# A change to a kernel

A Trainium2 kernel in Tile for eight cores. Each change is traced through the code before it is run; then its result is given, and at the end why.

## The inputs

From the reference program:

~~~python
kernel_name = 'mk_flamingo_gated_d1_seqx_r2_031799'
~~~

The reference program's inputs, by name, type and shape, before any split over the cores:

~~~text
x: bfloat16 [4, 1024, 512]
ctx_1024: bfloat16 [4, 1024, 512]
g_xattn: bfloat16 [1]
g_ffn: bfloat16 [1]
L0_xattn_Wq: bfloat16 [512, 512]
L0_xattn_bq: bfloat16 [512]
L0_xattn_Wk: bfloat16 [512, 512]
L0_xattn_bk: bfloat16 [512]
L0_xattn_Wv: bfloat16 [512, 512]
L0_xattn_bv: bfloat16 [512]
L0_xattn_Wo: bfloat16 [512, 512]
L0_xattn_bo: bfloat16 [512]
L0_ffn_router_w: bfloat16 [16, 512]
L0_ffn_router_b: bfloat16 [16]
L0_ffn_w1: bfloat16 [16, 512, 2048]
L0_ffn_b1: bfloat16 [16, 2048]
L0_ffn_w2: bfloat16 [16, 2048, 512]
L0_ffn_b2: bfloat16 [16, 512]
~~~

## The kernel

This version passes the check below. Parts that the changes do not touch are left out, as marked.

~~~python
import numpy as np
import ml_dtypes
from concourse.libnrt import PhysicalAddress
from concourse.replica_groups import get_dma_mask_from_physical, logical_to_physical_core_id
import concourse.bass as bass
from concourse import mybir
from concourse.kernels.custom_comms.mesh import tile_mesh_allgather_device, tile_mesh_alltoall_device
F32 = mybir.dt.float32
BF16 = mybir.dt.bfloat16
I32 = mybir.dt.int32
U32 = mybir.dt.uint32
ALU = mybir.AluOpType
ACT = mybir.ActivationFunctionType
AX = mybir.AxisListType
GROUPS = [list(range(8))]
P = 128
D = 512
NT = 4096
TPC = 512
TT = 4
E = 16
CAP = 640
NB = CAP // P
SA = 256
SB = CAP - SA
DFF = 2048
FC = DFF // P
SC = 32.0 ** -0.5
def input_shard_spec():
    return {
        "L0_ffn_w1": (("core_a", "core_b", "hbm"), None, None),
        "L0_ffn_b1": (("core_a", "core_b", "hbm"), None),
# ... lines 33 to 47 stand in the diff
        for h in range(6):
            c[r * 6 + h, 420 + h] = 1.0
    tok = np.zeros((8 * 128, TT, 2), np.float32)
    for r in range(8):
        for t in range(TT):
            ids = (t // 2) * 2048 + r * 256 + (t % 2) * 128 + np.arange(128)
            tok[r * 128:(r + 1) * 128, t, 0] = ids // 16 * 16
            tok[r * 128:(r + 1) * 128, t, 1] = ids % 16
    msk = np.zeros((8, 2, 8, 128), np.float32)
# ... lines 57 to 59 left out
def kernel(tc, ins, outs):
# ... lines 61 to 67 left out
    pid = nc.partition_id()
    with tc.tile_pool(name="flg", bufs=1) as flg:
        fl = flg.tile([1, 1], I32, name="fl")
        with tc.manual_schedule():
            bad = fast_body(tc, nc, ins, x_d, ctx_d, out_d, pid, fl)
        with tc.If(bad > 0):
            safe_body(tc, nc, ins, x_d, ctx_d, out_d, pid)
def fast_body(tc, nc, ins, x_d, ctx_d, out_d, pid, fl):
    cc_np, tok_np, msk_np = const_tables()
    c_d = nc.inline_tensor(cc_np)
    b_d = nc.inline_tensor(np.concatenate([np.eye(128), np.triu(np.ones((128, 128)), 1)], 1).astype(ml_dtypes.bfloat16))
    tok_d = nc.inline_tensor(tok_np)
    msk_d = nc.inline_tensor(msk_np)
    V_, G_, S_, T_ = nc.vector, nc.gpsimd, nc.scalar, nc.tensor
    with (
        tc.tile_pool(name="cst", bufs=1) as cst,
        tc.tile_pool(name="wts", bufs=1) as wts,
        tc.tile_pool(name="act", bufs=1) as act,
        tc.tile_pool(name="wrk", bufs=2) as wrk,
        tc.tile_pool(name="drm", bufs=1, space=bass.MemoryType.DRAM) as drm,
    ):
        NYA, NYB = 4096, 6144
        x2m = drm.tile([2, 256, D], BF16, name="x2m")
        x2a = drm.tile([NT, D], BF16, name="x2a")
        ymA = drm.tile([2, SA, D], BF16, name="ymA")
        ymB = drm.tile([6, P, D], BF16, name="ymB")
        ya = drm.tile([NYA + NYB, D], BF16, name="ya")
        cntR = act.tile([16, E + 1], F32, name="cntR")
        Tas = [act.tile([48, P], F32, name=f"Ta{h}") for h in range(2)]
        AR = [act.tile([P, 2, 256], BF16, name=f"AR{h}") for h in range(2)]
        AO = [act.tile([P, 2, 256], BF16, name=f"AO{h}") for h in range(2)]
        shared = [AR[0][:], AR[1][:], x2a[:], ya[:], cntR[:], Tas[0][:], Tas[1][:]]
        st1_cm = tc.tile_pool(name="st1", bufs=1)
        st1 = st1_cm.__enter__()
        def pool(name, bufs, **kw):
            cm = tc.tile_pool(name=name, bufs=bufs, **kw)
            return cm, cm.__enter__()
        PS = dict(space=bass.MemoryType.PSUM, reuse_waits="tile")
        psS_cm, psS = pool("psS", 2, **PS)
        psA_cm, psA = pool("psA", 1, **PS)
        psM_cm, psM0 = pool("psM", 3, **PS)
        cur = {"m": psM0}
        def misc(shape, dt):
            return cur["m"].tile(shape, dt, name="mps")
        sem_i = [0]
        def send(dst, src, **kw):
            cc = cur["cc"]
            sem = cc.sems[sem_i[0]]
            sem_i[0] += 1
            inc = cc.remote_dma_broadcast_einops(dst, src, remote_sem=sem, **kw)
            cc.wait_inc(sem, inc, acquire=[dst])
        hp = pid % 2
        hc = hp * 256
        pair = (pid // 2) * 1024
        own, oth = pid * TPC, pair + 512 - hp * 512
        x_sb = st1.tile([P, 8, D], BF16, name="x_sb")
        cf = cst.tile([P, CW], F32, name="cf")
        ctxT = st1.tile([P, 4, 1024], BF16, name="ctxT")
        raw = {n: st1.tile([P, 2, D], BF16, name="raw" + n) for n in ("Wk", "Wq")}
        WT = {n: st1.tile([P, 4, 256], BF16, name="T_" + n) for n in ("Wk", "Wq", "Wv")}
        WT["Wo"] = act.tile([P, 4, D], BF16, name="T_Wo")
        cb = cst.tile([P, 2 * P], BF16, name="cb")
        def load_x(eng, blk):
            r0 = (own if blk % 2 else oth) + (blk // 2) * 256
            eng.dma_start(out=x_sb[:, 2 * blk:2 * blk + 2, :], in_=x_d[bass.ds(r0, 256), :].rearrange("(t p) d -> p t d", p=P))
        load_x(S_, 0)
        S_.dma_start(out=cb[:], in_=b_d[:, :])
        for n in ("Wk", "Wq"):
            S_.dma_start(out=raw[n][:, 0, :], in_=ins["L0_xattn_" + n][bass.ds(hc, P), :])
        for c in range(4):
            nc.sync.dma_start_transpose(out=ctxT[:, c, :], in_=ctx_d[bass.ds(pair, 1024), c * P:(c + 1) * P])
        for c in range(4):
            nc.sync.dma_start_transpose(out=WT["Wv"][:, c, :], in_=ins["L0_xattn_Wv"][bass.ds(hc, 256), c * P:(c + 1) * P])
        for n in ("Wk", "Wq"):
            nc.sync.dma_start(out=raw[n][:, 1, :], in_=ins["L0_xattn_" + n][bass.ds(hc + P, P), :])
        for c in range(4):
            nc.sync.dma_start_transpose(out=WT["Wo"][:, c, :], in_=ins["L0_xattn_Wo"][:, bass.ds((hc if c < 2 else 256 - hc) + (c % 2) * P, P)])
        load_x(nc.sync, 2)
        load_x(nc.sync, 3)
        nc.sync.dma_start(out=cf[:], in_=c_d[:, :])
        brows = cst.tile([36, P], BF16, name="brows")
        G_.dma_start(out=brows[0:2, :], in_=ins["L0_xattn_bq"][bass.ds(hc, 256)].rearrange("(a p) -> a p", p=P))
        G_.dma_start(out=brows[2:4, :], in_=ins["L0_xattn_bk"][bass.ds(hc, 256)].rearrange("(a p) -> a p", p=P))
        G_.dma_start(out=brows[4:36, :], in_=ins["L0_ffn_b1"].rearrange("e (a p) -> (e a) p", p=P))
        gg = cst.tile([P, 2], BF16, name="gg")
        G_.dma_start(out=gg[:, 0:1], in_=ins["g_xattn"].unsqueeze(0).to_broadcast([P, 1]))
        G_.dma_start(out=gg[:, 1:2], in_=ins["g_ffn"].unsqueeze(0).to_broadcast([P, 1]))
        bvb = cst.tile([P, 256], BF16, name="bvb")
        G_.dma_start(out=bvb[:], in_=ins["L0_xattn_bv"][bass.ds(hc, 256)].unsqueeze(0).to_broadcast([P, 256]))
        load_x(G_, 1)
        bob = cst.tile([P, D], BF16, name="bob")
        rbb = cst.tile([P, E], BF16, name="rbb")
        rw = cst.tile([E, D], BF16, name="rw")
        b2b = cst.tile([P, 2, D], BF16, name="b2b")
        tokf = cst.tile([P, TT, 2], F32, name="tokf")
        mskf = cst.tile([16, P], F32, name="mskf")
        w1s = wts.tile([P, 2, 4, DFF], BF16, name="w1s")
# ... lines 165 to 171 stand in the diff
        ones_f = cst.tile([P, 1], F32, name="ones_f")
        V_.memset(ones_f[:], 1.0)
        eb = cst.tile([P, 2], F32, name="eb")
        V_.memset(eb[:], 2.718281828459045)
        mhalf = cst.tile([P, 2], F32, name="mhalf")
        V_.memset(mhalf[:], -0.5)
        tg = cst.tile([P, 2], F32, name="tg")
        bobt = st1.tile([P, D], F32, name="bobt")
        def tg_init():
            S_.activation(out=tg[:], in_=gg[:], func=ACT.Tanh)
            G_.tensor_scalar(out=bobt[:], in0=bob[:], scalar1=tg[:, 0:1], scalar2=None, op0=ALU.mult)
        def transpose_g(n, g, evac):
            ps = misc([P, 4, P], BF16)
            for c in range(4):
                T_.transpose(ps[:, c, :], raw[n][:, g, c * P:(c + 1) * P], ident)
            evac(out=WT[n][:, :, g * P:(g + 1) * P], in_=ps[:])
        bcol = cst.tile([P, 36], F32, name="bcol")
        rwT = cst.tile([P, 4, E], BF16, name="rwT")
        xnT = st1.tile([P, 4, 1024], BF16, name="xnT")
        xr = act.tile([P, TT, D], F32, name="xr")
        QT = st1.tile([P, 2, 1024], BF16, name="QT")
        KT = st1.tile([P, 2, 1024], BF16, name="KT")
        V = st1.tile([P, 8, 256], BF16, name="V")
        AT = act.tile([P, 2, TPC], BF16, name="AT")
        def ln1_stats(h):
            mv = wrk.tile([P, 2, 2], F32, name="mv")
            for i in range(2):
                st = wrk.tile([P, 6], F32, name="bnst", bufs=4)
                V_.bn_stats(out=st[:], in_=x_sb[:, 2 * h + i, :])
                V_.bn_aggr(out=mv[:, i, :], in_=st[:])
            ve = wrk.tile([P, 2], F32, name="ve")
            V_.tensor_scalar(out=ve[:], in0=mv[:, :, 1], scalar1=1e-5, scalar2=None, op0=ALU.add)
            rs = wrk.tile([P, 2], F32, name="rs")
            G_.tensor_tensor(out=rs[:], in0=ve[:], in1=mhalf[:], op=ALU.pow)
            return mv, rs
        def ln1_apply(h, mv, rs, i):
            t = 2 * h + i
            xn = st1.tile([P, D], BF16, name="xn", bufs=4)
            (G_ if h > 1 else V_).tensor_scalar(out=xn[:], in0=x_sb[:, t, :], scalar1=mv[:, i, 0:1], scalar2=rs[:, i:i + 1], op0=ALU.subtract, op1=ALU.mult)
            return xn
        def xn_transpose(t, xn, evac):
            ps = misc([P, 4, P], BF16)
            for c in range(4):
                T_.transpose(ps[:, c, :], xn[:, c * P:(c + 1) * P], ident)
            evac(out=xnT[:, :, t * P:(t + 1) * P], in_=ps[:])
        def k_proj(g, h, ps=None):
            ps = misc([P, 512], F32)
            for c in range(4):
                T_.matmul(ps[:], lhsT=WT["Wk"][:, c, g * P:(g + 1) * P], rhs=ctxT[:, c, h * 512:(h + 1) * 512], start=(c == 0), stop=(c == 3))
            V_.tensor_scalar(out=KT[:, g, h * 512:(h + 1) * 512], in0=ps[:], scalar1=bcol[:, 2 + g:3 + g], scalar2=None, op0=ALU.add)
        def q_proj(g, h):
            ps = misc([P, 256], F32)
            for c in range(4):
                T_.matmul(ps[:], lhsT=WT["Wq"][:, c, g * P:(g + 1) * P], rhs=xnT[:, c, h * 256:(h + 1) * 256], start=(c == 0), stop=(c == 3))
            V_.tensor_scalar(out=QT[:, g, h * 256:(h + 1) * 256], in0=ps[:], scalar1=bcol[:, g:g + 1], scalar2=None, op0=ALU.add)
        def v_proj(kt):
            ps = misc([P, 256], F32)
            for c in range(4):
                T_.matmul(ps[:], lhsT=ctxT[:, c, kt * P:(kt + 1) * P], rhs=WT["Wv"][:, c, :], start=(c == 0), stop=(c == 3))
# ... lines 231 to 233 left out
        wide = ones[:].unsqueeze(1).to_broadcast([P, 4, P])
        def keep_busy(n):
            ps = misc([P, 4, P], F32)
            for _ in range(n):
                T_.matmul(ps[:], lhsT=ones[:], rhs=wide, start=True, stop=True)
# ... lines 239 to 247 left out
        bps = misc([P, 36], BF16)
        T_.transpose(bps[:], brows[:], ident[0:36, 0:36])
        V_.tensor_copy(out=bcol[:], in_=bps[:])
        k_proj(0, 0)
        q_proj(0, 0)
        G_.dma_start(out=bob[:], in_=ins["L0_xattn_bo"].unsqueeze(0).to_broadcast([P, D]))
        G_.dma_start(out=rbb[:], in_=ins["L0_ffn_router_b"].unsqueeze(0).to_broadcast([P, E]))
        G_.dma_start(out=rw[:], in_=ins["L0_ffn_router_w"])
        G_.dma_start(out=b2b[:], in_=ins["L0_ffn_b2"].unsqueeze(0).to_broadcast([P, 2, D]))
        G_.dma_start(out=tokf[:].rearrange("p t v -> p (t v)"), in_=tok_d[bass.ds(pid * 128, 128), :])
        G_.dma_start(out=mskf[:], in_=msk_d[bass.ds(pid * 16, 16), :])
# ... lines 259 to 266 left out
        ext = act.tile([P, 2, 2, 256], F32, name="ext")
        def guard(h):
            lim = wrk.tile([P, 2], F32, name="lim")
            V_.tensor_reduce(out=lim[:], in_=ext[:, h], axis=AX.X, op=ALU.add)
            ok = wrk.tile([P, 1], F32, name="ok")
            V_.tensor_scalar(out=ok[:], in0=lim[:, 1:2], scalar1=1e25, scalar2=None, op0=ALU.is_le)
            V_.scalar_tensor_tensor(out=M[:, 2 * h:2 * h + 2, E], in0=lim[:, 0:1].to_broadcast([P, 2]), scalar=1e30, in1=ok[:].to_broadcast([P, 2]), op0=ALU.is_le, op1=ALU.mult)
# ... lines 274 to 282 stand in the diff
            V_.scalar_tensor_tensor(out=nb[:], in0=nt[:, 0, 0:E], scalar=float(CAP), in1=na[:], op0=ALU.min, op1=ALU.subtract)
# ... lines 284 to 290 stand in the diff
            return u // 16, (i % 2 if u < 16 else i // 2), (i // 2 if u < 16 else i % 2), u % 4
        def scores(u, j):
            h, qb, g, kp = unit(u)
            sp = psS.tile([P, 2, 2, 256], F32, name="sps")
            for k in range(2):
                kt = 2 * kp + k
                for i in range(2):
# ... lines 298 to 304 stand in the diff
            h, qb, g, kp = unit(u)
            if kp == 0:
                acc[0] = psA.tile([P, 2, 256], F32, name="acc")
            a = acc[0]
            pt = pts.pop(u)
            for k in range(2):
                kt = 2 * kp + k
                for hd in range(4):
                    T_.matmul(a[32 * hd:32 * hd + 32, 0, :], lhsT=V[:, kt, (4 * g + hd) * 32:(4 * g + hd) * 32 + 32], rhs=pt[hd // 2][:, hd % 2, k, :],
                              start=(kt == 0), stop=(kt == 7), skip_group_check=True)
                for hd in range(4):
                    T_.matmul(a[32 * hd:32 * hd + 32, 1, :], lhsT=ones[:, 0:32], rhs=pt[hd // 2][:, hd % 2, k, :],
                              start=False, stop=(kt == 7), skip_group_check=True)
            if kp == 3:
                ac = st1.tile([P, 2, 256], F32, name="ac", bufs=2)
                V_.tensor_copy(out=ac[:], in_=a[:])
                def norm(ac=ac, g=g, h=h, i=(u // 4) % 4, dst=(AT[:, g, h * 256:(h + 1) * 256] if qb else AO[h][:, g, :])):
                    r = st1.tile([P, 256], F32, name="rsm", bufs=2)
                    V_.reciprocal(out=r[:], in_=ac[:, 1, :])
                    (V_ if i == 3 else G_).tensor_tensor(out=dst, in0=ac[:, 0, :], in1=r[:], op=ALU.mult)
                    for m, v in ((0, ac[:, 1, :]), (1, r[:])):
                        if i == 0:
                            G_.tensor_copy(out=ext[:, h, m, :], in_=v)
                        else:
                            (V_ if i == 3 else G_).tensor_tensor(out=ext[:, h, m, :], in0=ext[:, h, m, :], in1=v, op=ALU.add)
# ... lines 330 to 336 stand in the diff
        M = act.tile([P, TT, E + 1], BF16, name="M")
        Mc = act.tile([P, 3, E], BF16, name="Mc")
        x2fs = {}
        x2Ts = {}
        def o_proj(t):
            ps = misc([P, 512], F32)
            for g in range(4):
                src = AT[:, g, t * P:(t + 1) * P] if g < 2 else AR[t // 2][:, g - 2, (t % 2) * P:(t % 2 + 1) * P]
                T_.matmul(ps[:], lhsT=src, rhs=WT["Wo"][:, g, :], start=(g == 0), stop=(g == 3))
            V_.scalar_tensor_tensor(out=xr[:, t, :], in0=ps[:], scalar=tg[:, 0:1], in1=xr[:, t, :], op0=ALU.mult, op1=ALU.add)
            st = wrk.tile([P, 6], F32, name="bnst", bufs=4)
            V_.bn_stats(out=st[:], in_=xr[:, t, :])
            mv = wrk.tile([P, 2], F32, name="mv2")
            V_.bn_aggr(out=mv[:], in_=st[:])
            ve = wrk.tile([P, 1], F32, name="ve2")
            V_.tensor_scalar(out=ve[:], in0=mv[:, 1:2], scalar1=1e-5, scalar2=None, op0=ALU.add)
            rs = wrk.tile([P, 1], F32, name="rs2")
            G_.tensor_tensor(out=rs[:], in0=ve[:], in1=mhalf[:, 0:1], op=ALU.pow)
            return mv, rs
        def ln2_apply(t, mv, rs):
            x2f = wrk.tile([P, D], F32, name="x2f")
            V_.tensor_scalar(out=x2f[:], in0=xr[:, t, :], scalar1=mv[:, 0:1], scalar2=rs[:], op0=ALU.subtract, op1=ALU.mult)
            x2h = wrk.tile([P, 2, D], BF16, name="x2h")
            V_.tensor_copy(out=x2h[:, 0, :], in_=x2f[:])
            nc.sync.dma_start(out=x2m[t // 2, (t % 2) * P:(t % 2 + 1) * P, :], in_=x2h[:, 0, :])
            V_.tensor_tensor(out=x2h[:, 1, :], in0=x2f[:], in1=x2h[:, 0, :], op=ALU.subtract)
            x2fs[t] = x2h
        def x2_transpose(t):
            tp = misc([P, 8, P], BF16)
            for c in range(8):
                T_.transpose(tp[:, c, :], x2fs[t][:, c // 4, (c % 4) * P:(c % 4 + 1) * P], ident)
            x2T = wrk.tile([P, 8, P], BF16, name="x2T")
            V_.tensor_copy(out=x2T[:], in_=tp[:])
            x2Ts[t] = x2T
        def router(h):
            lp = misc([P, 2, E], F32)
            for i in range(2):
                for c in range(8):
                    T_.matmul(lp[:, i, :], lhsT=x2Ts[2 * h + i][:, c, :], rhs=rwT[:, c % 4, :], start=(i == 0 and c == 0), stop=(c == 7), skip_group_check=True)
            lg = wrk.tile([P, 2, E], F32, name="lg")
            V_.tensor_tensor(out=lg[:], in0=lp[:], in1=rbb[:].unsqueeze(1).to_broadcast([P, 2, E]), op=ALU.add)
            idxu = wrk.tile([P, 2, 8], U32, name="idxu")
# ... lines 379 to 382 left out
            V_.tensor_tensor(out=oh[:, hs], in0=iota[:, 0:E].unsqueeze(1).unsqueeze(1).to_broadcast([P, 2, 2, E]),
                             in1=idxf[:, hs, :].unsqueeze(3).to_broadcast([P, 2, 2, E]), op=ALU.is_equal)
            V_.tensor_tensor(out=M[:, hs, 0:E], in0=oh[:, hs, 0, :], in1=oh[:, hs, 1, :], op=ALU.add)
            if h == 0:
                G_.tensor_copy(out=Mc[:, 0, :], in_=M[:, 0, 0:E])
                G_.tensor_tensor(out=Mc[:, 1, :], in0=M[:, 0, 0:E], in1=M[:, 1, 0:E], op=ALU.add)
            else:
                G_.tensor_tensor(out=Mc[:, 2, :], in0=Mc[:, 1, :], in1=M[:, 2, 0:E], op=ALU.add)
        def x2_send(h):
            send(x2a[h * 2048:(h + 1) * 2048, :].flatten(), x2m[h].flatten(), repeat="R c -> S (R c)")
        def counts(h):
            cps = misc([1, E + 1], F32)
            for i in range(2):
                T_.matmul(cps[:], lhsT=ones[:, 0:1], rhs=M[:, 2 * h + i, :], start=(i == 0), stop=(i == 1))
            cnt = wrk.tile([1, E + 1], F32, name="cnt")
            V_.tensor_copy(out=cnt[:], in_=cps[:])
            send(cntR[8 * h:8 * h + 8, :], cnt[:], repeat="R p c -> S (R p) c")
        aA = act.tile([P, TT, 2], F32, name="aA")
        isA = act.tile([P, TT, 2], F32, name="isA")
        tmpA = act.tile([P, TT, 2, E], F32, name="tmpA")
        def pos_a():
            pp = misc([P, 2, E], F32)
# ... lines 405 to 415 left out
            hi = wrk.tile([P, 2, 2], F32, name="hia")
# ... lines 417 to 419 left out
        def table_oh(hi, lo, nt, nh):
# ... lines 421 to 428 left out
            for v in range(2):
                h = wrk.tile([P, 4, 2, 48], BF16, name=f"ohv{v}", bufs=1)
                (G_ if v else V_).tensor_tensor(out=h[:, 0:nt, :, 0:rows], in0=ohx[:, 0:2 * nt, 0:rows].rearrange("p (t k) r -> p t k r", k=2),
                                                in1=tokf[:, 0:nt, v:v + 1].unsqueeze(3).to_broadcast([P, nt, 2, rows]), op=ALU.mult)
                hv.append(h)
            return hv, ohl
        def table(hv, ohl, nt, nh):
            rows = 8 * nh
            Tp = misc([rows, P], F32)
            for t in range(nt):
                for k in range(2):
                    for v in range(2):
                        T_.matmul(Tp[:], lhsT=hv[v][:, t, k, 0:rows], rhs=ohl[:, 2 * t + k, :], start=(t == 0 and k == 0 and v == 0), stop=(t == nt - 1 and k == 1 and v == 1))
            Ts = wrk.tile([48, P], F32, name="Ts")
            V_.tensor_copy(out=Ts[0:rows], in_=Tp[:])
            Ta = Tas[0 if nh == 4 else 1]
            send(Ta[0:rows], Ts[0:rows], rearrange="R (S h) l -> S (R h) l")
            return Ta
        def gather_idx(Ta, nh, col):
            rows = 8 * nh
            ip = misc([P, nh], F32)
            T_.matmul(ip[:], lhsT=Ta[0:rows, :], rhs=cf[0:rows, col:col + nh], start=True, stop=True)
            idg = wrk.tile([P, 6], I32, name="idg")
            V_.tensor_scalar(out=idg[:, 0:nh], in0=ip[:], scalar1=float(NT - 1), scalar2=None, op0=ALU.min)
            return idg
        def gather_x(idg, nh, src):
            xgs = []
            for b in range(nh):
                xg = wrk.tile([P, D], BF16, name="xg", bufs=6)
                G_.indirect_dma_start(out=xg[:], out_offset=None, in_=src, in_offset=bass.IndirectOffsetOnAxis(ap=idg[:, b:b + 1], axis=0))
                xgs.append(xg)
            return xgs
        def x_block(xg, XT, b, nb, evac):
            ps = misc([P, 4, P], BF16)
            for c in range(4):
                T_.transpose(ps[:, c, :], xg[:, c * P:(c + 1) * P], ident)
            evac(out=XT[:, b // nb, :, (b % nb) * P:(b % nb + 1) * P], in_=ps[:])
        def rw_prep():
            rps = misc([P, 4, E], BF16)
            for c in range(4):
                T_.transpose(rps[:, c, :], rw[:, c * P:(c + 1) * P], ident[0:E, 0:E])
            V_.tensor_copy(out=rwT[:], in_=rps[:])
        def xr_init(t):
            G_.tensor_tensor(out=xr[:, t, :], in0=bobt[:], in1=x_sb[:, 4 * (t // 2) + 2 + t % 2, :], op=ALU.add)
        fill = {u: [] for u in range(-1, 40)}
        def at(u, f, *a):
            fill[u].append((f, a))
        lnb = {}
        def lnb_stats(blk):
            lnb[blk] = ln1_stats(blk)
        def lnb_a(blk, i):
            lnb[blk, i] = ln1_apply(blk, *lnb[blk], i)
        def lnb_x(blk, i):
            xn_transpose(2 * blk + i, lnb[blk, i], vcopy)
        def xchg(h):
            cc = cur["cc"]
            sem = cc.sems[sem_i[0]]
            sem_i[0] += 1
            for arm in tc.SwitchCoreId([mybir.EngineType.Pool], n=256):
                rank = arm.logical % 8
                me, peer = [logical_to_physical_core_id(arm.logical - rank + r, arm.node_id_4) for r in (rank, rank ^ 1)]
                to = PhysicalAddress.from_phys(peer, node_id=arm.node_id_4)
                mask = get_dma_mask_from_physical(me, peer)
                cc.remote_dma(AR[h][:], AO[h][:], remote_sem=sem, pid=to.pnc, routing_id=to.rid, dma_engine_mask=mask)
                cc.wait_inc(sem, get_dma_mask_from_physical(peer, me).bit_count(), acquire=[AR[h][:]])
        def open_cc():
            cur["cm"] = tc.collective(replica_groups=GROUPS, shared_outs=shared, sems=16)
            cur["cc"] = cur["cm"].__enter__()
        for i in range(8):
            at(1 + i // 2, v_proj, i)
        at(1, tg_init)
        for i in range(2):
            at(1, lnb_x, 1, i)
        at(2, q_proj, 0, 1)
        at(5, transpose_g, "Wk", 1, vcopy)
        at(5, transpose_g, "Wq", 1, vcopy)
        at(6, k_proj, 1, 0)
# ... lines 506 to 510 left out
        for blk in (2, 3):
            for i in range(2):
                at(3 * blk + 2 + i, lnb_a, blk, i)
                at((11 if blk == 2 else 15) + i, lnb_x, blk, i)
# ... lines 515 to 519 left out
        at(14, open_cc)
        at(14, xchg, 0)
        at(20, q_proj, 0, 3)
        at(24, q_proj, 1, 3)
        at(28, xchg, 1)
        st = {}
        def ochain(t):
            st["ln", t] = o_proj(t)
# ... lines 528 to 542 stand in the diff
            st["Ta"] = table(*st["hla"], 2, 4)
        def s_idxa():
            st["idg"] = gather_idx(st["Ta"], 4, 416)
        def s_gath():
            st["xgA"] = gather_x(st["idg"], 4, x2a[0:2048, :])
        at(26, s_posa)
        at(28, s_taba)
        at(31, s_idxa)
# ... lines 551 to 557 left out
        for u in range(32):
            for f, a in fill[u]:
# ... lines 560 to 568 left out
        avsm(31)
        for cm in (psM_cm, psA_cm, psS_cm, st1_cm):
            cm.__exit__(None, None, None)
        psH_cm, psH = pool("psH", 3, **PS)
        psY_cm, psY = pool("psY", 2, **PS)
        psO_cm, cur["m"] = pool("psO", 3, **PS)
        st2_cm = tc.tile_pool(name="st2", bufs=1, reuse_waits="tile")
        st2 = st2_cm.__enter__()
# ... lines 577 to 583 stand in the diff
            hp = psH.tile([P, 512], F32, name="hp")
            for c in range(4):
                T_.matmul(hp[:, 0:n], lhsT=w1s[:, e, c, f * P:(f + 1) * P], rhs=XT[:, e, c, :], start=(c == 0), stop=(c == 3))
            S_.activation(out=hTs[e][:, f, 0:n], in_=hp[:, 0:n], func=ACT.Gelu, bias=bcol[:, 4 + e * FC + f:5 + e * FC + f])
        def mm2(e, s, dst):
            yp = psY.tile([P, 512], F32, name="yp")
            for f in range(FC):
                T_.matmul(yp[:], lhsT=hTs[e][:, f, s * P:(s + 1) * P], rhs=w2s[:, e, f, :], start=(f == 0), stop=(f == FC - 1))
            yb = wrk.tile([P, D], BF16, name="yb")
            V_.tensor_tensor(out=yb[:], in0=yp[:], in1=b2b[:, e, :], op=ALU.add)
            nc.sync.dma_start(out=dst, in_=yb[:])
# ... lines 595 to 601 left out
        lchain(2)
        lchain(3)
        for f in range(0, 5):
            mm1(0, f, XTA, SA)
        x2_transpose(2)
        mm1(0, 5, XTA, SA)
        mm1(0, 6, XTA, SA)
        x2_transpose(3)
        for f in range(7, 10):
            mm1(0, f, XTA, SA)
        guard(1)
        router(1)
        for f in range(10, 14):
            mm1(0, f, XTA, SA)
        counts(1)
        x2_send(1)
        for f in range(14, 16):
# ... lines 619 to 645 stand in the diff
            V_.tensor_scalar(out=isA[:, 0:2, :], in0=aA[:, 0:2, :], scalar1=float(SA), scalar2=None, op0=ALU.is_lt)
            inB = sm4("inB")
            V_.scalar_tensor_tensor(out=inB[:], in0=b[:], scalar=float(SB), in1=kept[:], op0=ALU.is_lt, op1=ALU.mult)
            V_.tensor_tensor(out=inB[:], in0=inB[:], in1=isA[:], op=ALU.is_gt)
            g1 = sm4("g1b")
            V_.tensor_scalar(out=g1[:], in0=b[:], scalar1=128.0, scalar2=None, op0=ALU.is_ge)
            blk = sm4("blk")
            V_.scalar_tensor_tensor(out=blk[:], in0=b[:], scalar=256.0, in1=g1[:], op0=ALU.is_ge, op1=ALU.add)
            lo = sm4("lob")
            V_.scalar_tensor_tensor(out=lo[:], in0=blk[:], scalar=-128.0, in1=b[:], op0=ALU.mult, op1=ALU.add)
            hi = sm4("hib")
            V_.scalar_tensor_tensor(out=hi[:], in0=idxf[:], scalar=3.0, in1=blk[:], op0=ALU.mult, op1=ALU.add)
            dr = sm4("dr")
            V_.tensor_scalar(out=dr[:], in0=inB[:], scalar1=-1000.0, scalar2=1000.0, op0=ALU.mult, op1=ALU.add)
            V_.tensor_tensor(out=hi[:], in0=hi[:], in1=dr[:], op=ALU.add)
            st["b"] = (b, blk, kept, inB)
            return hi, lo
        def rows_and_gates():
            b, blk, kept, inB = st["b"]
            tb = act.tile([P, TT, 2, E], F32, name="tmpB")
            rA, rB = sm4("rA"), sm4("rB")
            V_.tensor_tensor(out=tb[:], in0=oh[:], in1=cf[:, 384:400].unsqueeze(1).unsqueeze(1).to_broadcast([P, TT, 2, E]), op=ALU.mult)
            V_.tensor_reduce(out=rA[:], in_=tb[:], axis=AX.X, op=ALU.add)
            V_.tensor_tensor(out=rA[:], in0=rA[:], in1=aA[:], op=ALU.add)
            keptA = sm4("keptA")
            V_.tensor_tensor(out=keptA[:], in0=isA[:], in1=kept[:], op=ALU.mult)
            V_.tensor_tensor(out=rA[:], in0=rA[:], in1=keptA[:], op=ALU.mult)
# ... lines 673 to 679 stand in the diff
            V_.tensor_tensor(out=dv[:], in0=vals[:, :, 1], in1=vals[:, :, 0], op=ALU.subtract)
            ev = act.tile([P, TT], F32, name="ev")
            for i in range(2):
                G_.tensor_tensor(out=ev[:, 2 * i:2 * i + 2], in0=eb[:], in1=dv[:, 2 * i:2 * i + 2], op=ALU.pow)
            gt = sm4("gt")
            den = act.tile([P, TT], F32, name="den")
            V_.tensor_scalar(out=den[:], in0=ev[:], scalar1=1.0, scalar2=None, op0=ALU.add)
            V_.reciprocal(out=gt[:, :, 0], in_=den[:])
            V_.tensor_tensor(out=gt[:, :, 1], in0=gt[:, :, 0], in1=ev[:], op=ALU.mult)
            gk = sm4("gk")
            V_.tensor_tensor(out=gk[:], in0=gt[:], in1=kept[:], op=ALU.mult)
            dn2 = act.tile([P, TT], F32, name="dn2")
            V_.tensor_reduce(out=dn2[:], in_=gk[:], axis=AX.X, op=ALU.add)
# ... lines 693 to 695 left out
            V_.tensor_tensor(out=gw[:], in0=gk[:], in1=rd2[:].unsqueeze(2).to_broadcast([P, TT, 2]), op=ALU.mult)
            V_.tensor_scalar(out=gw[:], in0=gw[:], scalar1=tg[:, 1:2], scalar2=None, op0=ALU.mult)
        ohb = table_oh(*pos_b(), 4, 6)
        for f in range(5, 15):
            mm1(1, f, XTA, SA)
        TaB = table(*ohb, 4, 6)
        mm1(1, 15, XTA, SA)
        mm2(0, 0, ymA[0, 0:P, :])
        idB = gather_idx(TaB, 6, 420)
        xgB = gather_x(idB, 6, x2a[:, :])
        mm2(0, 1, ymA[0, P:2 * P, :])
        send(ya[0:2048, :].flatten(), ymA[0].flatten(), repeat="R c -> S (R c)")
        for b in range(6):
            x_block(xgB[b], XTB, b, 3, vcopy)
            if b == 2:
                mm2(1, 0, ymA[1, 0:P, :])
        mm2(1, 1, ymA[1, P:2 * P, :])
        send(ya[2048:4096, :].flatten(), ymA[1].flatten(), repeat="R c -> S (R c)")
        rows_and_gates()
        flag()
        for e in range(2):
# ... lines 717 to 757 stand in the diff
def safe_tables():
    c = np.zeros((128, 410), np.float32)
    c[:, 0:128] = np.arange(128)[None, :]
    c[:, 128:256] = np.triu(np.ones((128, 128)), 1)
    c[:, 256:384] = np.eye(128)
    for h in range(10):
        for r in range(8):
            c[r * 10 + h, 384 + h] = 1.0
    c[:, 394:410] = np.arange(16)[None, :] * CAP
    tok = np.zeros((8 * 128, TT), np.float32)
    for r in range(8):
        for t in range(TT):
            tok[r * 128:(r + 1) * 128, t] = r * TPC + t * 128 + np.arange(128)
    msk = np.zeros((8 * 8, 128), np.float32)
# ... lines 772 to 774 left out
def safe_body(tc, nc, ins, x_d, ctx_d, out_d, pid):
# ... lines 776 to 779 left out
    with (
        tc.tile_pool(name="cst", bufs=1) as cst,
        tc.tile_pool(name="wts", bufs=1) as wts,
        tc.tile_pool(name="act", bufs=1) as act,
        tc.tile_pool(name="wrk", bufs=3) as wrk,
        tc.tile_pool(name="sml", bufs=4) as sml,
        tc.tile_pool(name="psS", bufs=2, space=bass.MemoryType.PSUM) as psS,
        tc.tile_pool(name="psA", bufs=1, space=bass.MemoryType.PSUM) as psA,
        tc.tile_pool(name="psM", bufs=2, space=bass.MemoryType.PSUM) as psM,
        tc.tile_pool(name="drm", bufs=1, space=bass.MemoryType.DRAM) as drm,
    ):
        st1_cm = tc.tile_pool(name="st1", bufs=1)
        st1 = st1_cm.__enter__()
        cw = {}
        x_sb = st1.tile([P, TT, D], BF16, name="x_sb")
        nc.sync.dma_start(out=x_sb[:], in_=x_d[bass.ds(pid * TPC, TPC), :].rearrange("(t p) d -> p t d", p=P))
        ctx_sb = st1.tile([P, 8, D], BF16, name="ctx_sb")
        nc.scalar.dma_start(out=ctx_sb[:], in_=ctx_d[bass.ds((pid // 2) * 1024, 1024), :].rearrange("(t p) d -> p t d", p=P))
        cf = cst.tile([P, 410], F32, name="cf")
        nc.sync.dma_start(out=cf[:], in_=c_d[:, :])
        for n in ("Wk", "Wq", "Wv", "Wo"):
            w = st1.tile([P, 4, D], BF16, name="raw_" + n)
            nc.sync.dma_start(out=w[:], in_=ins["L0_xattn_" + n].rearrange("(t p) d -> p t d", p=P))
            cw[n] = w
        tokf = cst.tile([P, TT], F32, name="tokf")
        nc.sync.dma_start(out=tokf[:], in_=tok_d[bass.ds(pid * 128, 128), :])
        mskf = cst.tile([8, P], F32, name="mskf")
        nc.sync.dma_start(out=mskf[:], in_=msk_d[bass.ds(pid * 8, 8), :])
        brows = cst.tile([40, P], BF16, name="brows")
# ... lines 809 to 811 left out
        bvb = cst.tile([P, D], BF16, name="bvb")
        nc.scalar.dma_start(out=bvb[:], in_=ins["L0_xattn_bv"].unsqueeze(0).to_broadcast([P, D]))
        bob = cst.tile([P, D], BF16, name="bob")
        nc.scalar.dma_start(out=bob[:], in_=ins["L0_xattn_bo"].unsqueeze(0).to_broadcast([P, D]))
        rbb = cst.tile([P, E], BF16, name="rbb")
        nc.scalar.dma_start(out=rbb[:], in_=ins["L0_ffn_router_b"].unsqueeze(0).to_broadcast([P, E]))
        rw = cst.tile([E, D], BF16, name="rw")
        nc.scalar.dma_start(out=rw[:], in_=ins["L0_ffn_router_w"])
        b2b = cst.tile([P, 2, D], BF16, name="b2b")
        nc.scalar.dma_start(out=b2b[:], in_=ins["L0_ffn_b2"].unsqueeze(0).to_broadcast([P, 2, D]))
# ... lines 822 to 835 left out
        identf = cf[:, 256:384]
# ... lines 837 to 840 left out
        ones_f = cst.tile([P, P], F32, name="ones_f")
# ... lines 842 to 891 left out
        AT = act.tile([P, 4, TPC], BF16, name="AT")
# ... lines 893 to 911 left out
        for t in range(TT):
            at = st1.tile([P, D], BF16, name="at", bufs=2)
            for hd in range(16):
# ... lines 915 to 918 left out
                mx = sml.tile([P, 1], F32, name="smx")
# ... lines 920 to 922 left out
                pt = wrk.tile([P, 8, P], BF16, name="pt")
# ... lines 924 to 941 left out
        st2_cm = tc.tile_pool(name="st2", bufs=1, reuse_waits="tile")
        st2 = st2_cm.__enter__()
        xr = act.tile([P, TT, D], F32, name="xr")
# ... lines 945 to 949 left out
        x2a = drm.tile([NT, D], BF16, name="x2a")
# ... lines 951 to 982 left out
        oh = act.tile([P, TT, 2, E], F32, name="oh")
# ... lines 984 to 994 left out
        pos = act.tile([P, TT, 2], F32, name="pos")
        pre = act.tile([P, TT, E], F32, name="pre")
        for t in range(TT):
            pp = psM.tile([P, E], F32, name="mps")
# ... lines 999 to 1015 left out
        gw = act.tile([P, TT, 2], F32, name="gw")
# ... lines 1017 to 1051 left out
        ya = drm.tile([8 * 2 * CAP, D], BF16, name="ya")
# ... lines 1053 to 1078 left out
        for t in range(TT):
            ys = []
            for k in range(2):
                yg = st2.tile([P, D], BF16, name="yg", bufs=4)
                nc.gpsimd.indirect_dma_start(out=yg[:], out_offset=None, in_=ya[:, :], in_offset=bass.IndirectOffsetOnAxis(ap=sli[:, t, k:k + 1], axis=0))
                ys.append(yg)
            a1 = st2.tile([P, D], F32, name="a1", bufs=2)
            nc.vector.scalar_tensor_tensor(out=a1[:], in0=ys[0][:], scalar=gw[:, t, 0:1], in1=xr[:, t, :], op0=ALU.mult, op1=ALU.add)
            ob = st2.tile([P, D], BF16, name="ob", bufs=2)
# ... lines 1088 to 1093 left out
~~~

## The check

Each version is built for the chip and then run in the instruction-level simulator with its race detector on. The run must end, and the outputs must be finite and agree with the reference within bounds. A version can fail by a data race, a semaphore race, a deadlock, NaN or inf, wrong values, a read of memory that it has not written, or a refusal by the build. The simulator fills memory that was never written with NaN and refuses most reads of bytes that still belong to an earlier tile. Tile gives a tile its slot at its first write; tiles of one tag take their slots in the order in which the code first writes them, while other ready work may be reordered; a deadlock over slots is found when the kernel is built. The race detector takes semaphore waits and drains, with what follows from them, as order. Queue order serves between TensorE's matmuls and transposes, except in the row-tile case below; on another engine it does not order a compute instruction's write after an earlier compute instruction's read, whatever the distance. It also counts as data races, when nothing orders them, two engines on one PSUM bank and 32-partition quadrant, reads included; two matmuls from different row tiles of one tiling mode into one bank and quadrant; and two Pool instructions in which different Q7 cores both read or both write the same 16 partitions, the cores being counted from each operand's start partition. A wait on an engine's compute instruction covers its earlier compute instructions. Most reads of SBUF or PSUM bytes last written under another tensor's name are refused, padding included.

## Change 1, to the kernel above

~~~diff
--- before.py
+++ after.py
@@ -33,15 +33,18 @@
         "L0_ffn_w2": (("core_a", "core_b", "hbm"), None, None),
         "L0_ffn_b2": (("core_a", "core_b", "hbm"), None),
     }
-CW = 128 * 3 + 16 * 2 + 4 + 6
+CW = 128 * 3 + 16 * 2 + 4 + 6 + 8
 def const_tables():
     c = np.zeros((128, CW), np.float32)
-    c[:, 0:128] = np.eye(128)
+    c[:, 0:128] = 1.0
     c[:, 128:256] = np.arange(128)[None, :]
     c[:, 256:384] = np.triu(np.ones((128, 128)), 1)
     e = np.arange(16)
     c[:, 384:400] = ((e % 2) * 2048 + (e // 2) * 256)[None, :]
-    c[:, 400:416] = (4096 + (e % 2) * 3072 + (e // 2) * 128)[None, :]
+    c[:, 400:416] = (4096 + (e % 2) * 1024 + (e // 2) * 128)[None, :]
+    for i in range(16):
+        for j in range(8):
+            c[i, 426 + j] = float(i % 8 < j)
     for r in range(8):
         for h in range(4):
             c[r * 4 + h, 416 + h] = 1.0
@@ -165,7 +168,6 @@
         w2s = wts.tile([P, 2, FC, D], BF16, name="w2s")
         ident = cb[:, 0:P]
         tri = cb[:, P:2 * P]
-        identf = cf[:, 0:128]
         iota = cf[:, 128:256]
         ones = cst.tile([P, P], BF16, name="ones")
         V_.memset(ones[:], 1.0)
@@ -274,9 +276,13 @@
         def flag():
             fp = misc([1, 2, E + 1], F32)
             T_.matmul(fp[:, 0, :], lhsT=ones_f[0:16, :], rhs=cntR[:], start=True, stop=False, skip_group_check=True)
-            T_.matmul(fp[:, 1, :], lhsT=ones_f[0:8, :], rhs=cntR[0:8, :], start=False, stop=True, skip_group_check=True)
+            T_.matmul(fp[:, 1, 0:E], lhsT=ones_f[0:8, :], rhs=kA[:], start=False, stop=True, skip_group_check=True)
             nt = wrk.tile([1, 2, E + 1], F32, name="nt")
-            V_.tensor_copy(out=nt[:], in_=fp[:])
+            V_.tensor_copy(out=nt[:, 0, :], in_=fp[:, 0, :])
+            V_.tensor_copy(out=nt[:, 1, 0:E], in_=fp[:, 1, 0:E])
+            mk = wrk.tile([1, 1], F32, name="mk")
+            V_.tensor_reduce(out=mk[:], in_=nt[:, 1, 0:E], axis=AX.X, op=ALU.max)
+            V_.tensor_scalar(out=mk[:], in0=mk[:], scalar1=float(2 * SA), scalar2=None, op0=ALU.is_gt)
             na = wrk.tile([1, E], F32, name="na")
             V_.tensor_scalar(out=na[:], in0=nt[:, 1, 0:E], scalar1=float(SA), scalar2=None, op0=ALU.min)
             nb = wrk.tile([1, E], F32, name="nb")
@@ -284,7 +290,7 @@
             mx = wrk.tile([1, 1], F32, name="mx")
             V_.tensor_reduce(out=mx[:], in_=nb[:], axis=AX.X, op=ALU.max)
             b1 = wrk.tile([1, 1], F32, name="b1")
-            V_.tensor_scalar(out=b1[:], in0=mx[:], scalar1=float(SB), scalar2=None, op0=ALU.is_gt)
+            V_.tensor_scalar(out=b1[:], in0=mx[:], scalar1=float(SB), scalar2=mk[:], op0=ALU.is_gt, op1=ALU.max)
             V_.scalar_tensor_tensor(out=fl[:], in0=nt[:, 0, E:E + 1], scalar=4095.5, in1=b1[:], op0=ALU.is_lt, op1=ALU.max)
         def unit(u):
             i = (u // 4) % 4
@@ -298,7 +304,7 @@
                     b = 32 * (2 * j + i)
                     T_.matmul(sp[:, i, k, :], lhsT=KT[b:b + 32, g, kt * P:(kt + 1) * P], rhs=QT[b:b + 32, g, (2 * h + qb) * 256:(2 * h + qb + 1) * 256],
                               start=(k == 0), stop=True, skip_group_check=(k == 1))
-            pt = st1.tile([P, 2, 2, 256], BF16, name="pt", bufs=6)
+            pt = st1.tile([P, 2, 2, 256], BF16, name="pt", bufs=5)
             S_.activation(out=pt[:], in_=sp[:], func=ACT.Exp, scale=SC)
             pts.setdefault(u, []).append(pt)
         def avsm(u):
@@ -330,7 +336,7 @@
                 if u % 16 == 15:
                     norm()
                 else:
-                    fill[{19: 23, 23: 27, 27: 29}.get(u, u + 2)].append((norm, ()))
+                    fill[{19: 24, 23: 27, 27: 29}.get(u, u + 2)].append((norm, ()))
         idxf = act.tile([P, TT, 2], F32, name="idxf")
         vals = act.tile([P, TT, 8], F32, name="vals")
         oh = act.tile([P, TT, 2, E], F32, name="oh")
@@ -528,15 +534,15 @@
         def lchain(t):
             ln2_apply(t, *st["ln", t])
         at(18, ochain, 0)
+        at(19, lchain, 0)
         at(19, ochain, 1)
-        at(19, lchain, 0)
         at(20, lchain, 1)
-        at(20, x2_transpose, 0)
-        at(21, x2_transpose, 1)
-        at(21, guard, 0)
-        at(22, router, 0)
-        at(23, counts, 0)
-        at(23, x2_send, 0)
+        at(21, x2_transpose, 0)
+        at(22, x2_transpose, 1)
+        at(22, guard, 0)
+        at(23, router, 0)
+        at(24, counts, 0)
+        at(24, x2_send, 0)
         def s_posa():
             st["hla"] = table_oh(*pos_a(), 2, 4)
         def s_taba():
@@ -577,7 +583,6 @@
         XTA = act.tile([P, 2, 4, SA], BF16, name="XTA")
         XTB = st2.tile([P, 2, 4, SB], BF16, name="XTB")
         hTs = {}
-        land = st2.tile([P, TT, 8, D], BF16, name="land")
         def mm1(e, f, XT, n):
             if f == 0:
                 hTs[e] = st2.tile([P, FC, SB], BF16, name="hT", bufs=2)
@@ -619,27 +624,37 @@
             mm1(0, f, XTA, SA)
         for f in range(0, 5):
             mm1(1, f, XTA, SA)
+        kA = act.tile([8, E], F32, name="kA")
+        ones_w = cf[0:8, 0:128]
         rowi = act.tile([P, TT, 2], I32, name="rowi")
         gw = act.tile([P, TT, 2], F32, name="gw")
         def sm4(name):
             return act.tile([P, TT, 2], F32, name=name)
         def pos_b():
-            pp = misc([P, 5, E], F32)
+            cp = misc([8, E], F32)
+            T_.matmul(cp[:], lhsT=cf[0:16, 426:434], rhs=cntR[:, 0:E], start=True, stop=True)
+            V_.tensor_scalar(out=kA[:], in0=cp[:], scalar1=-1.0, scalar2=float(CAP), op0=ALU.mult, op1=ALU.add)
+            V_.tensor_tensor(out=kA[:], in0=kA[:], in1=cntR[0:8, 0:E], op=ALU.min)
+            V_.tensor_scalar(out=kA[:], in0=kA[:], scalar1=0.0, scalar2=None, op0=ALU.max)
+            pp = misc([P, 6, E], F32)
             T_.matmul(pp[:, 0:4, :], lhsT=tri, rhs=M[:, :, 0:E], start=True, stop=False, skip_group_check=True)
             T_.matmul(pp[:, 1:4, :], lhsT=ones[:], rhs=Mc[:], start=False, stop=False, skip_group_check=True)
             T_.matmul(pp[:, 4, :], lhsT=ones[:], rhs=Mc[:, 1, :], start=False, stop=False, skip_group_check=True)
             T_.matmul(pp[:, 4, :], lhsT=mskf[0:8, :], rhs=cntR[0:8, 0:E], start=False, stop=True, skip_group_check=True)
             T_.matmul(pp[:, 0:4, :], lhsT=mskf[:], rhs=cntR[:, 0:E].unsqueeze(1).to_broadcast([16, 4, E]), start=False, stop=True, skip_group_check=True)
+            T_.matmul(pp[:, 5, :], lhsT=ones_w, rhs=kA[:], start=False, stop=True, skip_group_check=True)
+            po = act.tile([P, E], F32, name="po")
+            V_.tensor_scalar(out=po[:], in0=pp[:, 5, :], scalar1=float(-SA), scalar2=0.0, op0=ALU.add, op1=ALU.max)
+            V_.tensor_tensor(out=po[:], in0=pp[:, 4, :], in1=po[:], op=ALU.subtract)
             tmp = act.tile([P, TT, 2, E], F32, name="tmpB")
             V_.tensor_tensor(out=tmp[:], in0=oh[:], in1=pp[:, 0:4, :].unsqueeze(2).to_broadcast([P, TT, 2, E]), op=ALU.mult)
             pos = sm4("pos")
             V_.tensor_reduce(out=pos[:], in_=tmp[:], axis=AX.X, op=ALU.add)
-            V_.tensor_tensor(out=tmpA[:, 2:4], in0=oh[:, 2:4], in1=pp[:, 4:5, :].unsqueeze(2).to_broadcast([P, 2, 2, E]), op=ALU.mult)
+            V_.tensor_tensor(out=tmpA[:, 2:4], in0=oh[:, 2:4], in1=po[:].unsqueeze(1).unsqueeze(1).to_broadcast([P, 2, 2, E]), op=ALU.mult)
             V_.tensor_reduce(out=aA[:, 2:4, :], in_=tmpA[:, 2:4], axis=AX.X, op=ALU.add)
-            am = sm4("am")
-            V_.tensor_scalar(out=am[:], in0=aA[:], scalar1=float(SA), scalar2=None, op0=ALU.min)
             b = sm4("bslot")
-            V_.tensor_tensor(out=b[:], in0=pos[:], in1=am[:], op=ALU.subtract)
+            V_.tensor_scalar(out=b[:, 0:2], in0=aA[:, 0:2], scalar1=float(-SA), scalar2=None, op0=ALU.add)
+            V_.tensor_tensor(out=b[:, 2:4], in0=pos[:, 2:4], in1=aA[:, 2:4], op=ALU.subtract)
             kept = sm4("kept")
             V_.tensor_scalar(out=kept[:], in0=pos[:], scalar1=float(CAP), scalar2=None, op0=ALU.is_lt)
             V_.memset(isA[:, 2:4, :], 0.0)
@@ -673,7 +688,7 @@
             V_.tensor_tensor(out=tb[:], in0=oh[:], in1=cf[:, 400:416].unsqueeze(1).unsqueeze(1).to_broadcast([P, TT, 2, E]), op=ALU.mult)
             V_.tensor_reduce(out=rB[:], in_=tb[:], axis=AX.X, op=ALU.add)
             V_.tensor_tensor(out=rB[:], in0=rB[:], in1=b[:], op=ALU.add)
-            V_.scalar_tensor_tensor(out=rB[:], in0=blk[:], scalar=896.0, in1=rB[:], op0=ALU.mult, op1=ALU.add)
+            V_.scalar_tensor_tensor(out=rB[:], in0=blk[:], scalar=1920.0, in1=rB[:], op0=ALU.mult, op1=ALU.add)
             V_.tensor_tensor(out=rB[:], in0=rB[:], in1=inB[:], op=ALU.mult)
             V_.tensor_tensor(out=rowi[:], in0=rA[:], in1=rB[:], op=ALU.add)
             dv = act.tile([P, TT], F32, name="dv")
@@ -717,41 +732,62 @@
             for f in range(16):
                 mm1(e, f, XTB, SB)
         bad = nc.values_load(fl[0:1, 0:1], min_val=0, max_val=1)
+        land = st2.tile([P, TT, 8, D], BF16, name="land")
         V_.memset(land[:], 0.0)
-        for i in range(6):
-            mm2(i // 3, i % 3, ymB[i])
+        def yb_send(i):
             send(ya[NYA + i * 1024:NYA + (i + 1) * 1024, :].flatten(), ymB[i].flatten(), repeat="R c -> S (R c)")
-        cur["cm"].__exit__(None, None, None)
-        ygs = []
-        with tc.collective(replica_groups=GROUPS, shared_outs=[land[:]], sems=4, stream="o") as co:
-            for t in range(TT):
-                for k in range(2):
-                    yg = st2.tile([P, D], BF16, name="yg", bufs=8)
-                    G_.indirect_dma_start(out=yg[:], out_offset=None, in_=ya[:, :], in_offset=bass.IndirectOffsetOnAxis(ap=rowi[:, t, k:k + 1], axis=0))
-                    ygs.append(yg)
-            obs = []
-            for t in range(TT):
-                a1 = wrk.tile([P, D], F32, name="a1")
-                V_.scalar_tensor_tensor(out=a1[:], in0=ygs[2 * t][:], scalar=gw[:, t, 0:1], in1=xr[:, t, :], op0=ALU.mult, op1=ALU.add)
-                ob = wrk.tile([P, D], BF16, name="ob", bufs=4)
-                V_.scalar_tensor_tensor(out=ob[:], in0=ygs[2 * t + 1][:], scalar=gw[:, t, 1:2], in1=a1[:], op0=ALU.mult, op1=ALU.add)
-                obs.append(ob)
+        ygs, obs = {}, {}
+        def y_gather(t, hi):
+            for k in range(2):
+                yg = st2.tile([P, D], BF16, name="yg", bufs=8)
+                G_.indirect_dma_start(out=yg[:], out_offset=None, in_=ya[0:hi, :], in_offset=bass.IndirectOffsetOnAxis(ap=rowi[:, t, k:k + 1], axis=0))
+                ygs[t, k] = yg
+        def combine(t):
+            a1 = wrk.tile([P, D], F32, name="a1")
+            V_.scalar_tensor_tensor(out=a1[:], in0=ygs[t, 0][:], scalar=gw[:, t, 0:1], in1=xr[:, t, :], op0=ALU.mult, op1=ALU.add)
+            ob = wrk.tile([P, D], BF16, name="ob", bufs=4)
+            V_.scalar_tensor_tensor(out=ob[:], in0=ygs[t, 1][:], scalar=gw[:, t, 1:2], in1=a1[:], op0=ALU.mult, op1=ALU.add)
+            obs[t] = ob
+        def to_zero(ts):
+            cc = cur["co"]
+            sems = [cc.sems[t] for t in ts]
             for arm in tc.SwitchCoreId([mybir.EngineType.Pool], n=256):
                 rank = arm.logical % 8
                 phys = [logical_to_physical_core_id(arm.logical - rank + r, arm.node_id_4) for r in range(8)]
                 masks = [get_dma_mask_from_physical(phys[r], phys[0]) for r in range(8)]
                 if rank:
                     to = PhysicalAddress.from_phys(phys[0], node_id=arm.node_id_4)
-                    for t in range(TT):
-                        co.remote_dma(land[:, t, rank, :], obs[t][:], remote_sem=co.sems[t], pid=to.pnc, routing_id=to.rid, dma_engine_mask=masks[rank])
+                    for t, sem in zip(ts, sems):
+                        cc.remote_dma(land[:, t, rank, :], obs[t][:], remote_sem=sem, pid=to.pnc, routing_id=to.rid, dma_engine_mask=masks[rank])
                 else:
-                    co.wait_entry_barrier(synchronizes=[land[:]])
-                    for t in range(TT):
-                        co.wait_inc(co.sems[t], sum(m.bit_count() for m in masks[1:]), acquire=[land[:, t]])
+                    cc.wait_entry_barrier(synchronizes=[land[:]])
+                    for t, sem in zip(ts, sems):
+                        cc.wait_inc(sem, sum(m.bit_count() for m in masks[1:]), acquire=[land[:, t]])
         ov = out_d.rearrange("(r t p) d -> t p r d", r=8, t=TT)
-        for t in range(TT):
+        def write_out(t):
             nc.sync.dma_start(out=ov[t, :, 0, :], in_=obs[t][:])
             (S_ if t % 2 else nc.sync).dma_start(out=ov[t, :, 1:8, :], in_=land[:, t, 1:8, :])
+        for i in range(5):
+            mm2(i % 2, i // 2, ymB[i])
+            yb_send(i)
+        y_gather(0, NYA + 4096)
+        y_gather(1, NYA + 4096)
+        mm2(1, 2, ymB[5])
+        combine(0)
+        combine(1)
+        yb_send(5)
+        cur["cm"].__exit__(None, None, None)
+        cur["cm"] = tc.collective(replica_groups=GROUPS, shared_outs=[land[:]], sems=4, stream="o")
+        cur["co"] = cur["cm"].__enter__()
+        to_zero((0, 1))
+        y_gather(2, NYA + NYB)
+        y_gather(3, NYA + NYB)
+        combine(2)
+        combine(3)
+        to_zero((2, 3))
+        cur["cm"].__exit__(None, None, None)
+        for t in range(TT):
+            write_out(t)
         for cm in (st2_cm, psO_cm, psY_cm, psH_cm):
             cm.__exit__(None, None, None)
         return bad
~~~

### Trace

1. Hunks in order.
 - `CW` grows by 8 (426 to 434). `cf[:, 0:128]` turns from identity to ones, and columns 426..433 get `i % 8 < j`. The B row bases change.
 - `identf` goes.
 - `flag` reads `kA`, splits the PSUM copy and adds `mk`.
 - `pt` goes from 6 to 5 slots.
 - The norm of unit 19 moves from fill 23 to 24. The first-half router chain moves about one unit later.
 - `land` is created later.
 - `pos_b` gains `cp`, `kA`, `po` and a sixth PSUM row; `b` has two formulas.
 - The block factor goes from 896 to 1920.
 - The tail sends B blocks in a new order, gathers t = 0, 1 early and calls `to_zero` twice.

2. Table columns. The old width is 384+32+4+6 = 426, so the new columns start just past `420+h`, h ≤ 5. `cf[0:16, 426:434]` has shape [16, 8], in range. `ones_w = cf[0:8, 0:128]` is all ones. Every printed `fast_body` use of columns 0:128 is the removed `identf` or this one; omitted lines cannot be checked for that name.

3. `kA`. `cp[j,e]` sums both halves' counts of ranks below j. Then `kA = max(min(CAP - cp, cntR[0:8]), 0)`, the kept first-half tokens of rank j, because tokens are counted rank by rank. For j = 0, cp = 0 and kA = min(640, count). Vector reads `cp` from PSUM as its one tensor input; the next operation reads `kA` and `cntR[0:8]`, both SBUF starting at partition 0. The matmul writes `cp` from `start=True`, so nothing old is added.

4. `pp` now is [P, 6, E], 384 bytes, within one 2 KiB bank. Its first matmul has `start=True` and clears the bank's bits; row 5 comes later with `start=False`. Does row 5 add to garbage? The Trainium skill's PSUM page states that a first matmul clears the bits of the whole bank in the written quadrants and a later one overwrites where the bit is clear. Columns 80..95 were not written by the earlier matmuls, so row 5 is overwritten by the sum of `kA`. Its operands are 8 partitions starting at 0, like `mskf[0:8, :]`, all on TensorE.

5. `po` first holds max(KA - 256, 0), then `pp[:, 4] - po`; one PSUM input and one SBUF input. It is written before it is read, under its own name. First-half tokens past 256 get b = aA - 256. Second-half tokens get pos - aA, which is earlier second-half tokens plus total first-half overflow. With KA = 300, overflow takes slots 0..43 and second-half tokens start at 44: no collision. With KA ≤ 256, po is 0 and they start at 0.
 A first-half token with aA < 256 has negative b, but `isA` = 1 makes `inB` 0, so `dr` adds 1000 to `hi` and `rB` is multiplied by 0. Kept first-half tokens form a prefix, so their b stays below KA - 256. A dropped one has `kept` 0.

6. Row numbers. A slot in block blk at offset lo gives 4096 + (e%2)·1024 + (e//2)·128 + blk·128 + lo + blk·1920, that is blk·2048. The sender writes `ymB[i]` from `mm2(i % 2, i // 2, ...)` to 4096 + i·1024 + rank·128, with i = 2·blk + e%2. For blk = 1, e%2 = 1: i = 3, 4096 + 3072 on both sides. Last: i = 5, blk = 2, odd expert, 4096 + 5120 on both. `hi = idxf·3 + blk` still addresses the table per expert and block, matching XTB's `b // 3`, so computation and addressing agree.

7. Early gather. `y_gather(0, NYA + 4096)` covers i = 0..3, blocks 0 and 1 of each expert. Can a first-half token lie in block 2? That needs b ≥ 256, so KA > 512. `mk` is 1 for KA > 2·SA and the flag then selects the safe body, identically on all cores. The later `yb_send(4)` and `yb_send(5)` write from row 8192 up, outside the gather's view. `send` ends in `cc.wait_inc(sem, inc, acquire=[dst])`, so blocks 0..3 have arrived before the read. Reading inside the open collective is already the pattern of `gather_x`.

8. `flag`. `fp[:, 1, E]` is no longer written, but the copies take `nt[:, 0, :]` and `nt[:, 1, 0:E]`; only 0:E of row 1 is read, and `nt[:, 0, E]` feeds the guard test. `kA` was filled in `pos_b`, before `flag()`. The closure name exists by then. `scalar2=mk[:]` is a [1, 1] fp32 pointer scalar on partition 0; legal for Vector by the skill's scalar-operand rule.

9. Norm shift. For unit 19, i = 0 and the norm copies into `ext[:, 1]`; units 23 and 27 add at 27 and 29, unit 31 at once. The copy at 24 still precedes them. `AO[1]` is written by units 19 and 23 (qb = 0), at 24 and 27, before `at(28, xchg, 1)`. `ac` has 2 slots: 19 and 23 may both live, and 27's tile comes after the norm at 24. It closes.

10. The router chain. `lchain(0)` at 19 uses `st["ln", 0]` from 18. `x2_transpose` 21/22, `guard` 22, `router` 23, `counts` and `x2_send` 24 keep the needed order, before `s_posa` at 26. `x2h` and `x2T` hold two tiles of two slots, with t = 2, 3 only after the loop.

11. `pt` with 5 slots. Each unit writes two tiles, freed by `avsm`. Only `avsm(31)` follows the loop. A schedule that issues a unit and then `avsm` of the one before needs 4; both tiles two units ahead would need 6 and stall. The deciding lines 560 to 568 are left out, so this stays an open risk and no finding.

12. Semaphores. Main collective: two `xchg`, two `counts`, two `x2_send`, two tables, two `ymA`, six `ymB` = 16, equal to `sems=16`. The output collective uses `cc.sems[t]`, t = 0..3, once each over the two calls.

13. `to_zero` twice. Rank 0's Pool waits for t = 0, 1 before its gathers of t = 2, 3. The senders' first DMAs depend on their own `obs` and on the entry of all eight cores into the output collective, which each core opens before `to_zero`, so no cycle forms. `wait_entry_barrier` is issued twice by rank 0; whether a second call is only a repeated satisfied wait is not printed. `to_zero((0, 1))` reads `obs[0]`, `obs[1]`, filled by `combine`; `ob` has 4 slots and `yg` 8, so all stay live. `land` is memset before the collective opens, and `write_out` runs after the close, behind `acquire=[land[:, t]]`.

14. Space. `pt` releases 2 KiB in the first stage, the new tiles are tens of bytes, and `land` already took its slot at its memset. No growth of note.

15. Weighing. No printed line yields a certain fault; slot arithmetic, rows, flag and order agree. The riskiest new access is the early gather of `ya[0:hi]`, closed by the `wait_inc` in `send` and the `mk` test. Unseen risks are the `pt` depth and the second entry-barrier wait. The forecast is a pass.

Verdict before the run: it passes the check (chance of passing: 73 in 100).

### Result

The version passed the check.

## Why change 1 passed

A near version was refused by the build:

~~~text
ValueError: Not enough space for pool "st1" with 70 kb per partition, max_allocated=0 in MemoryType.SB. There was 37.75 kb per partition left
Pool allocated at kernel.py:118
~~~

From that version to this one (the hunks that bear on the fault; 4 others are left out):

~~~diff
--- before.py
+++ after.py
@@ -37,5 +37,5 @@
 def const_tables():
     c = np.zeros((128, CW), np.float32)
-    c[:, 0:128] = np.eye(128)
+    c[:, 0:128] = 1.0
     c[:, 128:256] = np.arange(128)[None, :]
     c[:, 256:384] = np.triu(np.ones((128, 128)), 1)
@@ -100,6 +100,5 @@
         AR = [act.tile([P, 2, 256], BF16, name=f"AR{h}") for h in range(2)]
         AO = [act.tile([P, 2, 256], BF16, name=f"AO{h}") for h in range(2)]
-        land = act.tile([P, TT, 8, D], BF16, name="land")
-        shared = [land[:], AR[0][:], AR[1][:], x2a[:], ya[:], cntR[:], Tas[0][:], Tas[1][:]]
+        shared = [AR[0][:], AR[1][:], x2a[:], ya[:], cntR[:], Tas[0][:], Tas[1][:]]
         st1_cm = tc.tile_pool(name="st1", bufs=1)
         st1 = st1_cm.__enter__()
@@ -307,5 +305,5 @@
                     T_.matmul(sp[:, i, k, :], lhsT=KT[b:b + 32, g, kt * P:(kt + 1) * P], rhs=QT[b:b + 32, g, (2 * h + qb) * 256:(2 * h + qb + 1) * 256],
                               start=(k == 0), stop=True, skip_group_check=(k == 1))
-            pt = st1.tile([P, 2, 2, 256], BF16, name="pt", bufs=6)
+            pt = st1.tile([P, 2, 2, 256], BF16, name="pt", bufs=5)
             S_.activation(out=pt[:], in_=sp[:], func=ACT.Exp, scale=SC)
             pts.setdefault(u, []).append(pt)
@@ -628,6 +626,5 @@
             mm1(1, f, XTA, SA)
         kA = act.tile([8, E], F32, name="kA")
-        ones_w = cst.tile([8, P], F32, name="ones_w")
-        V_.memset(ones_w[:], 1.0)
+        ones_w = cf[0:8, 0:128]
         rowi = act.tile([P, TT, 2], I32, name="rowi")
         gw = act.tile([P, TT, 2], F32, name="gw")
@@ -646,5 +643,5 @@
             T_.matmul(pp[:, 4, :], lhsT=mskf[0:8, :], rhs=cntR[0:8, 0:E], start=False, stop=True, skip_group_check=True)
             T_.matmul(pp[:, 0:4, :], lhsT=mskf[:], rhs=cntR[:, 0:E].unsqueeze(1).to_broadcast([16, 4, E]), start=False, stop=True, skip_group_check=True)
-            T_.matmul(pp[:, 5, :], lhsT=ones_w[:], rhs=kA[:], start=False, stop=True, skip_group_check=True)
+            T_.matmul(pp[:, 5, :], lhsT=ones_w, rhs=kA[:], start=False, stop=True, skip_group_check=True)
             po = act.tile([P, E], F32, name="po")
             V_.tensor_scalar(out=po[:], in0=pp[:, 5, :], scalar1=float(-SA), scalar2=0.0, op0=ALU.add, op1=ALU.max)
@@ -736,4 +733,5 @@
                 mm1(e, f, XTB, SB)
         bad = nc.values_load(fl[0:1, 0:1], min_val=0, max_val=1)
+        land = st2.tile([P, TT, 8, D], BF16, name="land")
         V_.memset(land[:], 0.0)
         def yb_send(i):
~~~

The tightest place is SBUF space. `land` is [P, 4, 8, 512] in BF16, 32 KiB per partition. The near version made it in `act`, which stays open while `st1` is open. The build then found 37.75 KiB left for `st1`, which needed 70.

The printed `st1` tiles add up to exactly 70 KiB with `pt` at `bufs=6`, 12 KiB of it in `pt`. The passing version writes `land = st2.tile(...)`, and `st2` opens only after `st1_cm` has exited, so `land` shares the space that `st1` gave back. `pt` at `bufs=5` brings `st1` to 68 KiB.

Taking `ones_w = cf[0:8, 0:128]`, with those columns set to 1.0, drops a separate [8, 128] F32 tile of 0.5 KiB. If the message's figure is exact and the left-out hunks add no tile, 37.75 + 32 + 0.5 = 70.25 KiB is now free. The printed `st2` tiles need 6 (`XTB`) + 24 (`hT`) + 32 (`land`) + 8 (`yg`) = 70 KiB, a likely margin of 0.25 KiB. With the separate `ones_w`, 69.75 would likely be too little for `st2` (not run).

The rule, that pools open together must fit in one partition's space, comes from the message. The simulator pass settles nothing about the chip.

The trace in hindsight. The arithmetic of steps 3 to 7 carried the pass, but the trace named the early gather as riskiest and missed the tight space.

One sentence of step 13 is false: "Rank 0's Pool waits for t = 0, 1 before its gathers". `cc.wait_inc` executes nothing by default; this core's later accesses to `land[:, t]` wait.

Step 14 made no sum: the printed tiles of `st1` take 68 KiB, those of `st2` 70.

Step 11 rested on left-out lines and step 13 left the second `wait_entry_barrier` open; the result settles, for this run, that five `pt` slots suffice and that the repeated call builds and runs.

To carry over. When a change moves a large tile between pools or adds a constant tile, add up in bytes the pools open at the same time, for each stage of the kernel.
